# A change to a kernel

A Trainium2 kernel in raw Bass. Each change is traced through the code before it is run; then its result is given, and at the end why.

## The inputs

From the reference program:

~~~python
kernel_name = 'mk_vit_tower_cls_d1_tok_img768_r4_fd944c'
~~~

The reference program's inputs, by name, type and shape:

~~~text
x: float32 [16, 3, 96, 96]
cls_tok: float32 [1, 1, 192]
L0_tok_W: float32 [192, 3, 16, 16]
L0_tok_b: float32 [192]
L0_attn_W_q: float32 [192, 192]
L0_attn_W_k: float32 [192, 192]
L0_attn_W_v: float32 [192, 192]
L0_attn_W_o: float32 [192, 192]
L0_ffn_Wg: float32 [192, 8]
L0_ffn_bg: float32 [8]
L0_ffn_W1: float32 [8, 192, 768]
L0_ffn_b1: float32 [8, 768]
L0_ffn_W2: float32 [8, 768, 192]
L0_ffn_b2: float32 [8, 192]
~~~

## The kernel

This version passes the check below. Parts that the changes do not touch are left out, as marked.

~~~python
import concourse.bass as bass
from concourse import mybir
from contextlib import ExitStack, nullcontext
F32 = mybir.dt.float32
BF16 = mybir.dt.bfloat16
FP16 = mybir.dt.float16
F32R = mybir.dt.float32r
I32 = mybir.dt.int32
U32 = mybir.dt.uint32
ALU = mybir.AluOpType
ACT = mybir.ActivationFunctionType
AX = mybir.AxisListType
IMAGES = 16
SEQ = 37
GROUP = 3
TOK = GROUP * SEQ
N = IMAGES * SEQ
TILES = -(-N // TOK)
ROWS = [min(TOK, N - t * TOK) for t in range(TILES)]
D = 192
DA, DB = 128, D - 128
HEADS, HD = 12, 16
HG = 4
GROUPS = HEADS // HG
KC = 6
E = 8
F = 768
FC = F // 128
EPS = 1e-5
BLK = 128
CAP = -(-N // BLK) * BLK
MAXB = CAP // BLK
SPARE = E * CAP
NB = (2 * N - E) // BLK + E
MINB = -(-2 * N // BLK)
C_TOK, C_IDX, C_GATE, PAY = 256, 257, 259, 261
A_HI, A_LO, B_HI, B_LO, W2_HL = 0, F, 2 * F, 3 * F, 4 * F
WCOLS = 4 * F + FC * 2 * D
EARLY = 6
G0, G1, LG = 0, TOK, 2 * TOK
PC = HD + 1
BLOCK_WARM_UP = 18
WPARTS = 3
FH = F // 2
LAG = 3
T_EXP, T_ROW, T_LIVE, T_COLS = 0, NB, 2 * NB, 2 * NB + 1
class Region:
    def __init__(self, nc, at, end):
        self.nc, self.at, self.end = nc, at, end
    def __call__(self, name, shape, dt=F32):
        size = mybir.dt.size(dt)
        for n in shape[1:]:
            size *= n
        t = self.nc.alloc_sbuf_tensor_at(name, shape, dt, offset=self.at)
        self.at += -(-size // 32) * 32
        assert self.at <= self.end, (name, self.at, self.end)
        return t
def vit_block(nc, patches, w_tok, tok_rows, tok_sel, w_qkv_a, w_qkv_b, rope_cos, rope_sin, mask,
              ident, ident_half, head_mask, w_o_a, w_o_b, w_g_a, w_g_b, iota8, w1_a, w1_bb, w1_b, b1, w2, b2,
              before, ones_half, tok_ids, pad_rows, row_base, block_steps, lower8, block_ids, expert_ids, out):
    xs = nc.dram_tensor("dispatched", (SPARE + BLK, PAY), F32, kind="Internal").ap()
    ctx = ExitStack()
    with ctx:
        def sem(name):
            return ctx.enter_context(nc.semaphore(name))
        bank = [ctx.enter_context(nc.psum_tensor(f"bank{i}", [128, 512], F32)) for i in range(8)]
        slab = ctx.enter_context(nc.sbuf_tensor("slab", [128, (nc.sbuf_bytes_remaining - 64) // 4], F32))
        start = -(-(nc.sbuf_base - slab.shape[1] * 4) // 32) * 32
        top = nc.sbuf_base
        gates_bank = [bank[5]] * (TILES - 2) + [bank[1], bank[2]]
        keep = Region(nc, start, top)
# ... lines 72 to 74 left out
        woa_sb = keep("woa_sb", [DA, D])
        wob_sb = keep("wob_sb", [DB, D])
        wga_sb = keep("wga_sb", [DA, E])
        wgb_sb = keep("wgb_sb", [DB + 1, E])
        iota_sb = keep("iota_sb", [128, E])
        b2_sb = keep("b2_sb", [2 * E, D])
        before_sb = keep("before_sb", [TOK, TOK], BF16)
        onesh_sb = keep("onesh_sb", [TOK, 128], BF16)
        tokids_sb = keep("tokids_sb", [TOK, TILES], U32)
        rowbase_sb = keep("rowbase_sb", [128, E])
        steps_sb = keep("steps_sb", [128, MAXB])
        lower8_sb = keep("lower8_sb", [128, E, E])
        blockids_sb = keep("blockids_sb", [128, NB])
        b1lo_sb = keep("b1lo_sb", [E, F], F32R)
        h = keep("h", [TOK, TILES, D])
        stats = keep("stats", [TOK, TILES, 6])
        mv = keep("mv", [TOK, TILES, 2])
        veps = keep("veps", [TOK, TILES])
        rstd = keep("rstd", [TOK, TILES])
        nhalf = keep("nhalf", [128, 1])
        preload = keep("preload", [128, 1])
        ao_at = keep.at
        ao = keep("ao", [TOK, 2, D])
        aota = keep("aota", [DA, 2, TOK])
        aotb = keep("aotb", [DB, 2, TOK])
# ... lines 100 to 103 left out
        hn2tb = keep("hn2tb", [DB + 1, 2, TOK])
        pay = keep("pay", [TOK, 3, PAY])
        gmax = keep("gmax", [TOK, TILES, 8])
        gidx = keep("gidx", [TOK, TILES, 8], U32)
# ... lines 108 to 120 left out
        blocks = keep("blocks", [128, E])
        ends = keep("ends", [128, E])
        table = keep("table", [128, NB])
        tablei = keep("tablei", [128, T_COLS], I32)
        spent = Region(nc, ao_at, after_ao)
        taken = spent("taken", [2 * E, 3, BLK], F32R)
# ... lines 127 to 129 left out
        raw = [Region(nc, w_at + e * WCOLS * 4, top)(f"raw{e}", [128, WCOLS], F32) for e in range(E)]
        moe = Region(nc, w_at + E * WCOLS * 4, top)
        xin = moe("xin", [BLK, 2, PAY])
        xahi = moe("xahi", [DA, BLK], F32R)
        xalo = moe("xalo", [DA, BLK], F32R)
        xb1 = moe("xb1", [128, BLK], F32R)
        xb2 = moe("xb2", [DB + 2, BLK], F32R)
        scratch = Region(nc, moe.at, top)
        over = scratch("over", [128, E, MAXB])
        blocks8 = scratch("blocks8", [128, E, E])
        passed = scratch("passed", [128, 2, NB, E])
        rest = scratch("rest", [128, E])
        tmp_nb = scratch("tmp_nb", [128, 2, NB])
        hid = moe("hid", [BLK, F])
        hthi = moe("hthi", [128, FC, BLK], F32R)
        htlo = moe("htlo", [128, FC, BLK], F32R)
        y1 = moe("y1", [BLK, D])
        gsel = moe("gsel", [BLK, 2, 2])
        gblk = moe("gblk", [BLK, NB])
        tokblk = moe("tokblk", [BLK, NB], U32)
        early = Region(nc, w_at + EARLY * WCOLS * 4, top)
        wqkva_sb = early("wqkva_sb", [DA, 3 * D])
        wqkvb_sb = early("wqkvb_sb", [DB, 3 * D])
        cos_sb = early("cos_sb", [TOK, D])
        sin_sb = early("sin_sb", [TOK, D])
# ... lines 155 to 220 left out
        scattered = [sem(f"scattered{b}") for b in range(3)]
        out_first = sem("out_first")
        count_done = sem("count_done")
        table_ready = sem("table_ready")
        padded = sem("padded")
        w1_hi = sem("w1_hi")
        w2_hi = sem("w2_hi")
# ... lines 228 to 235 left out
        xt_done = sem("xt_done")
        xhi_ready = sem("xhi_ready")
        xlo_ready = sem("xlo_ready")
        gate_ready = sem("gate_ready")
        l1_done = sem("l1_done")
        gelu_done = sem("gelu_done")
        ht_done = sem("ht_done")
        hthi_ready = sem("hthi_ready")
        htlo_ready = sem("htlo_ready")
        l2_done = sem("l2_done")
        y1_ready = sem("y1_ready")
        y_ready = sem("y_ready")
        added = sem("added")
        fixed = sem("fixed")
        dve_step = sem("dve_step")
        ATTN_LOADS = 16 * 4
        REST_LOADS = 16 * 16
        def blocks_in_use(engine):
            engine.wait_ge(table_ready, 1)
            live = engine.value_load(tablei[0:1, T_LIVE:T_LIVE + 1], min_val=MINB, max_val=NB)
            return lambda b: engine.If(live > b) if b >= MINB else nullcontext()
        def turned_copied(engine, t, g):
            if g < 2:
                engine.wait_ge(pt_act, 2 * t + g + 1)
            else:
                engine.wait_ge(pt_dve, t + 1)
        block = ctx.enter_context(nc.Block())
        @block.sync
        def _(sp):
            for c in range(WPARTS):
                ks = slice(c * KC // WPARTS, (c + 1) * KC // WPARTS)
                sp.dma_start(x_sb[:, 0, ks, :], patches[0][:, ks, :]).then_inc(ld_w[c], 16)
                sp.dma_start(wtok_sb[:, ks, :], w_tok[:, ks, :]).then_inc(ld_w[c], 16)
            sp.dma_start(tokrows_sb[:, :], tok_rows).then_inc(ld_embed, 16)
            sp.dma_start(toksel_sb[:, :], tok_sel).then_inc(ld_embed, 16)
            for t in range(1, TILES):
                sp.dma_start(x_sb[:, t], patches[t]).then_inc(ld_x[t], 16)
            sp.dma_start(ident_sb[:, :], ident).then_inc(ld_const, 16)
            sp.dma_start(identh_sb[:, :], ident_half).then_inc(ld_const, 16)
            for dst, src in ((wqkva_sb, w_qkv_a), (wqkvb_sb, w_qkv_b), (cos_sb, rope_cos), (sin_sb, rope_sin)):
                sp.dma_start(dst[:, :], src).then_inc(ld_attn, 16)
            for dst, src in ((mask_sb, mask), (headmask_sb, head_mask), (woa_sb, w_o_a), (wob_sb, w_o_b),
                             (wga_sb, w_g_a), (wgb_sb, w_g_b), (iota_sb, iota8), (before_sb, before),
                             (onesh_sb, ones_half), (tokids_sb, tok_ids), (rowbase_sb, row_base),
                             (steps_sb, block_steps), (lower8_sb, lower8), (blockids_sb, block_ids), (b2_sb, b2),
                             (expertids_sb, expert_ids)):
                sp.dma_start(dst[:], src).then_inc(ld_rest, 16)
            sp.dma_start(b1raw_sb[:, :], b1).then_inc(b1_raw, 16)
            def load_raw(e):
                sp.dma_start(raw[e][:, A_LO:A_LO + F], w1_a[:, e, :]).then_inc(w_raw[e], 16)
                sp.dma_start(raw[e][0:DB, B_LO:B_LO + F], w1_b[:, e, :]).then_inc(w_raw[e], 16)
                sp.dma_start(raw[e][:, B_HI:B_HI + F], w1_bb[:, e, :]).then_inc(w_raw[e], 16)
                sp.dma_start(raw[e][:, W2_HL:WCOLS].rearrange("p (f c) -> p f c", c=2 * D)[:, :, D:2 * D],
                             w2[:, e, :, :]).then_inc(w_raw[e], 16)
            for e in range(EARLY):
                load_raw(e)
            sp.dma_start(xs.rearrange("(a p) c -> p a c", p=BLK),
                         pad_rows.unsqueeze(1).to_broadcast([BLK, (SPARE + BLK) // BLK, PAY])).then_inc(padded, 16)
            sp.dma_start(out[N:N + BLK, :], pad_rows[:, 0:D]).then_inc(out_first, 16)
            sp.wait_ge(early_free, 1)
            for e in range(EARLY, E):
                load_raw(e)
            for t in range(TILES):
                n = ROWS[t]
                sp.wait_ge(h2_ready, t + 1)
                sp.dma_start(out[t * TOK:t * TOK + n, :], h[0:n, t, :]).then_inc(out_first, 16)
            sp.wait_ge(table_ready, 1)
            for b in range(3):
                sp.wait_ge(scattered[b], 32 * (TILES // 3))
            used = blocks_in_use(sp)
            for b in range(NB):
                with used(b):
                    row = sp.value_load(tablei[0:1, T_ROW + b:T_ROW + b + 1], min_val=0, max_val=SPARE)
                    if b >= 2:
                        sp.wait_ge(xt_done, b - 1)
                        sp.wait_ge(gate_ready, b - 1)
                    sp.dma_start(xin[:, b % 2, :], xs[bass.ds(row, BLK), :]).then_inc(xin_ld[b % 2], 16)
        @block.gpsimd
        def _(pool):
            def root(t, rnd):
                n = ROWS[t]
                pool.wait_ge(veps_ready, rnd * TILES + t + 1)
                nc.gpsimd.tensor_tensor(rstd[0:n, t:t + 1], veps[0:n, t:t + 1], nhalf[0:n, :], ALU.pow)\
                    .then_inc(rstd_ready, 1)
            def split_w2(e):
                pool.wait_ge(w2_hi, e + 1)
                hl = we[:, e, W2_HL:WCOLS].rearrange("p (f c) -> p f c", c=2 * D)
                whole = raw[e][:, W2_HL:WCOLS].rearrange("p (f c) -> p f c", c=2 * D)
                nc.gpsimd.tensor_tensor(hl[:, :, D:2 * D], whole[:, :, D:2 * D], hl[:, :, 0:D], ALU.subtract)\
                    .then_inc(lo_pool, 1)
            def split_w1(e):
                pool.wait_ge(w1_hi, e + 1)
                nc.gpsimd.tensor_tensor(we[:, e, A_LO:A_LO + F], raw[e][:, A_LO:A_LO + F], we[:, e, A_HI:A_HI + F],
                                        ALU.subtract)
                nc.gpsimd.tensor_tensor(we[0:DB, e, B_LO:B_LO + F], raw[e][0:DB, B_LO:B_LO + F],
                                        we[0:DB, e, B_HI:B_HI + F], ALU.subtract).then_inc(lo_pool, 1)
            def bias_rows(e0, e1):
                if e1 > EARLY:
                    pool.wait_ge(early_free, 1)
                pool.dma_start(we[DB:DB + 1, e0:e1, B_LO:B_LO + F], b1[e0:e1, :]).then_inc(b1_rows, 16)
                pool.dma_start(we[DB + 1:DB + 2, e0:e1, B_LO:B_LO + F], b1lo_sb[e0:e1, :]).then_inc(b1_rows, 16)
            def dispatch(t):
                n = ROWS[t]
                pool.wait_ge(row_ready, t + 1)
                if t == 0:
                    pool.wait_ge(padded, 16)
                for j in range(2):
                    pool.indirect_dma_start(xs, bass.IndirectOffsetOnAxis(ap=rowu[0:n, t, j:j + 1], axis=0),
                                            pay[0:n, t % 3, :], None).then_inc(scattered[t % 3], 16)
            pool.wait_ge(fixed, 1)
            nc.gpsimd.memset(vp[:, :, :, HD:HD + 1], 1.0).then_inc(ones_ready, 1)
            for t in range(TILES):
                root(t, 0)
            for t in range(TILES):
                n = ROWS[t]
                pool.wait_ge(rope_ready, t + 1)
                nc.gpsimd.tensor_tensor(qk[0:n, t, :], ropec[0:n, t % 2, :], ropes[0:n, t % 2, :], ALU.add)\
                    .then_inc(qk_ready, 1)
            pool.wait_ge(b1_lo, 1)
            bias_rows(0, EARLY)
            for i in range(TILES + 1):
                if i >= LAG:
# ... lines 358 to 360 left out
                if 1 <= i < EARLY:
                    split_w1(i - 1)
                    split_w2(i - 1)
            root(TILES - 2, 1)
            bias_rows(EARLY, E)
            split_w2(EARLY - 1)
            root(TILES - 1, 1)
            dispatch(TILES - 3)
            dispatch(TILES - 2)
            dispatch(TILES - 1)
            for e in range(EARLY, E):
                split_w2(e)
            pool.wait_ge(out_first, 16 * (TILES + 1))
            used = blocks_in_use(pool)
            for b in range(NB):
                with used(b):
                    pool.wait_ge(y_ready, b + 1)
                    pool.wait_ge(gate_ready, b + 1)
                    pool.indirect_dma_start(out, bass.IndirectOffsetOnAxis(ap=tokblk[:, b:b + 1], axis=0),
                                            y[:, b % 2, :], None, compute_op=ALU.add).then_inc(added, 16)
                    pool.wait_ge(added, 16 * (b + 1))
        @block.tensor
        def _(pe):
            mm = nc.tensor.matmul
            tr = nc.tensor.transpose
            for t in range(TILES):
                n = ROWS[t]
                if t >= 1:
                    pe.wait_ge(ld_x[t], 16)
                for k in range(KC):
                    if t == 0 and k * WPARTS % KC == 0:
                        pe.wait_ge(ld_w[k * WPARTS // KC], 32)
                    mm(bank[t][0:n, 0:D], x_sb[:, t, k, 0:n], wtok_sb[:, k, :], start=(k == 0), stop=False)
                if t == 0:
                    pe.wait_ge(ld_embed, 32)
                mm(bank[t][0:n, 0:D], toksel_sb[:, t * TOK:t * TOK + n], tokrows_sb[:, :], start=False, stop=True)\
                    .then_inc(embed_done, 1)
            def turn(src, bk, n, t):
                tr(bk[0:DA, 0:n], src[0:n, t, 0:DA], ident_sb[0:n, 0:n])
                return tr(bk[0:DB, 128:128 + n], src[0:n, t, DA:D], ident_sb[0:n, 0:n])
            def normal_t(t):
                pe.wait_ge(hn_ready, t + 1)
                pe.wait_ge(h_copied, min(TILES, 5 + t))
                if t >= 2:
                    pe.wait_ge(hnt_copied, t - 1)
                turn(hn, bank[4 + t % 2], ROWS[t], t).then_inc(hnt_done, 1)
            def project(t):
                n, b = ROWS[t], t % 2
# ... lines 409 to 438 left out
            def scores(t, groups):
# ... lines 440 to 442 left out
                for g in groups:
# ... lines 444 to 450 left out
                    mm(o, q, k, start=True, stop=False)
                    mm(o, identh_sb[0:n, 0:n], mask_sb[0:n, 0:n].unsqueeze(1).to_broadcast([n, HG, n]),
                       start=False, stop=True).then_inc(s_done, 1)
            def probs_t(t, groups):
# ... lines 455 to 481 left out
            def attended_t(t):
                pe.wait_ge(ao_ready, t + 1)
                b = t % 2
                n = ROWS[t]
                tr(bank[7][0:DA, 0:n], ao[0:n, b, 0:DA], ident_sb[0:n, 0:n])
                tr(bank[7][0:DB, TOK:TOK + n], ao[0:n, b, DA:D], ident_sb[0:n, 0:n]).then_inc(aot_done, 1)
            def out_project(t):
                n, b = ROWS[t], t % 2
                pe.wait_ge(aot_copied, t + 1)
                mm(bank[7][0:n, 2 * TOK:2 * TOK + D], aota[:, b, 0:n], woa_sb[:, :], start=True, stop=False)
                mm(bank[7][0:n, 2 * TOK:2 * TOK + D], aotb[:, b, 0:n], wob_sb[:, :], start=False, stop=True)\
                    .then_inc(wo_done, 1)
            def gates_t(t):
                n = ROWS[t]
                pe.wait_ge(hn_ready, TILES + t + 1)
                if 1 <= t < TILES - 2:
                    pe.wait_ge(row_ready, t)
                tr(gates_bank[t][0:DA, G0:G0 + n], pay[0:n, t % 3, 0:DA], ident_sb[0:n, 0:n])
                tr(gates_bank[t][0:DB, G1:G1 + n], pay[0:n, t % 3, DA:D], ident_sb[0:n, 0:n]).then_inc(hnt_done, 1)
            def logits(t):
                n, b = ROWS[t], t % 2
                pe.wait_ge(hnt_copied, TILES + t + 1)
                mm(gates_bank[t][0:n, LG:LG + E], hn2ta[:, b, 0:n], wga_sb[:, :], start=True, stop=False)
                mm(gates_bank[t][0:n, LG:LG + E], hn2tb[:, b, 0:n], wgb_sb[:, :], start=False, stop=True)\
                    .then_inc(lg_done, 1)
            def ranks(t):
                n = ROWS[t]
                pe.wait_ge(chosen_ready, t + 1)
                o = gates_bank[t][0:n, LG:LG + E]
                last = mm(o, before_sb[0:n, 0:n], member[0:n, t, :], start=True, stop=(t == 0))
                for u in range(t):
                    last = mm(o, onesh_sb[0:ROWS[u], 0:n], member[0:ROWS[u], u, :], start=False, stop=(u == t - 1))
                last.then_inc(rank_done, 1)
# ... lines 515 to 556 left out
            last.then_inc(count_done, 1)
            pe.wait_ge(table_ready, 1)
            def block_t(b):
                pe.wait_ge(xin_ld[b % 2], 16 * (b // 2 + 1))
                if b >= 1:
                    pe.wait_ge(xlo_ready, b)
                tr(bank[0][:, 0:BLK], xin[:, b % 2, 0:DA], ident_sb[:, :])
                tr(bank[0][:, BLK:2 * BLK], xin[:, b % 2, DA:2 * DA], ident_sb[:, :]).then_inc(xt_done, 1)
            def layer1(b, expert):
                pe.wait_ge(xlo_ready, b + 1)
                for hf in range(2):
                    if b >= 1:
                        pe.wait_ge(gelu_done, 2 * b - 1 + hf)
                    parts = ((xahi, A_HI), (xalo, A_HI), (xahi, A_LO), (xb1, B_HI), (xb2, B_LO))
                    for i, (x, c) in enumerate(parts):
                        rows = x.shape[0]
                        w = we[0:rows, bass.ds(expert, 1), c + hf * FH:c + hf * FH + FH].rearrange("p e c -> p (e c)")
                        last = mm(bank[1 + hf][:, 0:FH], x[:, :], w, start=(i == 0), stop=(i == 4))
                    last.then_inc(l1_done, 1)
            def hidden_t(b):
                for q, (f0, f1) in enumerate(((0, 4), (4, FC))):
                    pe.wait_ge(gelu_done, 2 * b + 2)
                    if b >= 1:
                        pe.wait_ge(htlo_ready, 2 * b - 1 + q)
                    for f in range(f0, f1):
                        last = tr(bank[3 + q][:, (f - f0) * 128:(f - f0) * 128 + 128], hid[:, f * 128:f * 128 + 128],
                                  ident_sb[:, :])
                    last.then_inc(ht_done, 1)
# ... lines 585 to 598 left out
            def expert_of(b):
                return pe.value_load(tablei[0:1, T_EXP + b:T_EXP + b + 1], min_val=0, max_val=E - 1)
# ... lines 601 to 626 left out
        def _(act):
            fn = nc.scalar.activation
            def copy_normal_t(t, da, dbuf, rnd, bk, c0, c1):
                n = ROWS[t]
                act.wait_ge(hnt_done, rnd * TILES + t + 1)
                fn(da, bk[0:DA, c0:c0 + n], ACT.Copy)
                fn(dbuf, bk[0:DB, c1:c1 + n], ACT.Copy).then_inc(hnt_copied, 1)
# ... lines 634 to 637 left out
            def first_t(t):
                if t == 0:
                    act.wait_ge(embed_done, TILES)
                if t >= 2:
                    act.wait_ge(v_done, t - 1)
                copy_normal_t(t, hnta[:, t % 2, 0:ROWS[t]], hntb[:, t % 2, 0:ROWS[t]], 0, bank[4 + t % 2],
                              0, 128)
            def v_parts(t):
                n, b = ROWS[t], t % 2
                act.wait_ge(v_done, t + 1)
                fn(vp[0:n, t, :, 0:HD], bank[2 + b][0:n, 0:D].rearrange("p (h d) -> p h d", d=HD), ACT.Copy)\
                    .then_inc(v_ready, 1)
# ... lines 650 to 653 left out
            def copy_q(t):
                n, b = ROWS[t], t % 2
                act.wait_ge(qkt_done, t + 1)
                if t >= 2:
                    act.wait_ge(s_done, GROUPS * (t - 1))
                fn(qta[:, b, 0:n], bank[6][0:DA, 0:n], ACT.Copy)
                fn(qtb[:, b, 0:n], bank[6][0:DB, 2 * TOK:2 * TOK + n], ACT.Copy).then_inc(qt_copied, 1)
# ... lines 661 to 673 left out
            def turned(t, g):
                n, b = ROWS[t], t % 2
                i = GROUPS * t + g
                act.wait_ge(pt_done, i + 1)
                if t >= 2:
                    act.wait_ge(pv_done, t - 1)
                fn(pt[0:n, b, HG * g:HG * g + HG, 0:n],
                   bank[3 + i % 2][0:n, 0:HG * TOK].rearrange("p (h s) -> p h s", s=TOK)[:, :, 0:n], ACT.Copy)\
                    .then_inc(pt_act, 1)
            def copy_attended(t):
                n, b = ROWS[t], t % 2
                act.wait_ge(aot_done, t + 1)
                if t >= 2:
                    act.wait_ge(wo_done, t - 1)
                fn(aota[:, b, 0:n], bank[7][0:DA, 0:n], ACT.Copy)
                fn(aotb[:, b, 0:n], bank[7][0:DB, TOK:TOK + n], ACT.Copy).then_inc(aot_copied, 1)
            def copy_second(t):
                n, b = ROWS[t], t % 2
                if t >= 2:
                    act.wait_ge(lg_done, t - 1)
                copy_normal_t(t, hn2ta[:, b, 0:n], hn2tb[0:DB, b, 0:n], 1, gates_bank[t], G0, G1)
            def gate_exp(t):
                n = ROWS[t]
                act.wait_ge(gneg_ready, t + 1)
                fn(gexp[0:n, t, :], gmax[0:n, t, :], ACT.Exp, bias=gneg[0:n, t:t + 1],
                   accum_out=gsum[0:n, t:t + 1]).then_inc(gexp_ready, 1)
            def round_w1(e):
                act.wait_ge(w_raw[e], 64)
                fn(we[:, e, A_HI:A_HI + F], raw[e][:, A_LO:A_LO + F], ACT.Copy)
                fn(we[:, e, B_HI:B_HI + F], raw[e][:, B_HI:B_HI + F], ACT.Copy).then_inc(w1_hi, 1)
            def round_w2(e):
                act.wait_ge(w_raw[e], 64)
                hl = we[:, e, W2_HL:WCOLS].rearrange("p (f c) -> p f c", c=2 * D)
                whole = raw[e][:, W2_HL:WCOLS].rearrange("p (f c) -> p f c", c=2 * D)
                fn(hl[:, :, 0:D], whole[:, :, D:2 * D], ACT.Copy).then_inc(w2_hi, 1)
# ... lines 709 to 745 left out
            def tokens_high(b):
                act.wait_ge(xt_done, b + 1)
                if b >= 1:
                    act.wait_ge(l1_done, 2 * b)
                fn(xahi[:, :], bank[0][:, 0:BLK], ACT.Copy)
                fn(xb1[:, :], bank[0][:, BLK:2 * BLK], ACT.Copy)
                fn(xb2[0:DB, :], bank[0][0:DB, BLK:2 * BLK], ACT.Copy).then_inc(xhi_ready, 1)
            def gelu(b, halves=(0, 1)):
                for hf in halves:
                    act.wait_ge(l1_done, 2 * b + hf + 1)
                    if b >= 1:
                        act.wait_ge(ht_done, 2 * b)
                    else:
                        act.wait_ge(table_ready, 1)
                    fn(hid[:, hf * FH:hf * FH + FH], bank[1 + hf][:, 0:FH], ACT.Gelu).then_inc(gelu_done, 1)
            def hidden_high(b):
                for q, (f0, f1) in enumerate(((0, 4), (4, FC))):
                    act.wait_ge(ht_done, 2 * b + q + 1)
                    if b >= 1:
                        act.wait_ge(l2_done, b)
                    fn(hthi[:, f0:f1, :], bank[3 + q][:, 0:(f1 - f0) * 128].rearrange("p (f s) -> p f s", s=128),
                       ACT.Copy).then_inc(hthi_ready, 1)
            def output_cross(b):
                act.wait_ge(l2_done, b + 1)
                act.wait_ge(gate_ready, b + 1)
                if b >= 1:
                    act.wait_ge(y_ready, b)
                fn(y1[:, :], bank[6 + b % 2][:, D:2 * D], ACT.Copy, scale=gblk[:, b:b + 1]).then_inc(y1_ready, 1)
# ... lines 774 to 790 left out
        def _(dve):
            v = nc.vector
            steps = [0]
            def step(ins):
                steps[0] += 1
                ins.then_inc(dve_step, 1)
                dve.wait_ge(dve_step, steps[0])
            def norm_stats(t):
                n = ROWS[t]
                step(v.bn_stats(stats[0:n, t, :], h[0:n, t, :]))
                step(v.bn_aggr(mv[0:n, t, :], stats[0:n, t, :]))
                v.tensor_scalar(veps[0:n, t:t + 1], mv[0:n, t, 1:2], EPS, None, ALU.add).then_inc(veps_ready, 1)
            def norm_apply(t, rnd):
                n = ROWS[t]
                c = slice(t, t + 1)
                dve.wait_ge(rstd_ready, rnd * TILES + t + 1)
                if rnd == 0:
                    v.tensor_scalar(hn[0:n, t, :], h[0:n, t, :], mv[0:n, t, 0:1], rstd[0:n, c], ALU.subtract,
                                    ALU.mult).then_inc(hn_ready, 1)
                    return
                if t >= 3:
                    dve.wait_ge(scattered[t % 3], 32 * (t // 3))
                v.tensor_scalar(pay[0:n, t % 3, 0:D], h[0:n, t, :], mv[0:n, t, 0:1], rstd[0:n, c], ALU.subtract,
                                ALU.mult)
                v.tensor_copy(pay[0:n, t % 3, C_TOK:C_TOK + 1].bitcast(U32), tokids_sb[0:n, t:t + 1])
                v.tensor_scalar(pay[0:n, t % 3, D:D + DB], h[0:n, t, DA:D], mv[0:n, t, 0:1], rstd[0:n, c],
                                ALU.subtract, ALU.mult).then_inc(hn_ready, 1)
            v.memset(nhalf[:, :], -0.5).then_inc(fixed, 1)
            v.memset(hn2tb[DB:DB + 1, :, :], 1.0).then_inc(fixed, 1)
            def split_w1(e):
                dve.wait_ge(w1_hi, e + 1)
                v.tensor_tensor(we[:, e, A_LO:A_LO + F], raw[e][:, A_LO:A_LO + F], we[:, e, A_HI:A_HI + F],
                                ALU.subtract)
                v.tensor_tensor(we[0:DB, e, B_LO:B_LO + F], raw[e][0:DB, B_LO:B_LO + F],
                                we[0:DB, e, B_HI:B_HI + F], ALU.subtract).then_inc(lo_dve, 1)
            for t in range(TILES + 1):
                if t < TILES:
# ... lines 828 to 831 left out
            dve.wait_ge(ld_rest, REST_LOADS)
            step(v.tensor_copy(b2hi_sb[:, :], b2_sb[:, :]))
            v.scalar_tensor_tensor(out=b2hl_sb[:, :], in0=b2hi_sb[:, :].bitcast(F32), scalar=expertids_sb[:, 0:1],
                                   in1=b2_sb[:, :], op0=ALU.mult, op1=ALU.add).then_inc(b2_split, 1)
            dve.wait_ge(b1_raw, 16)
            step(v.tensor_copy(b1hi_sb[:, :], b1raw_sb[:, :]))
            v.tensor_tensor(b1lo_sb[:, :], b1raw_sb[:, :], b1hi_sb[:, :], ALU.subtract).then_inc(b1_lo, 1)
            def rope(t):
                n, b = ROWS[t], t % 2
# ... lines 841 to 844 left out
                v.tensor_tensor(ropec[0:n, b, :].rearrange("p (a c) -> p a c", a=2), x,
                                cos_sb[0:n, :].unsqueeze(1).to_broadcast([n, 2, D]), ALU.mult)
                x = bank[6 + b][0:n, 0:2 * D].rearrange("p (c s) -> p c s", s=2)
                turned = ropes[0:n, b, :].rearrange("p (c s) -> p c s", s=2)
                sn = sin_sb[0:n, :].rearrange("p (c s) -> p c s", s=2)
                for a in range(2):
                    for s in range(2):
                        cs = slice(a * D // 2, (a + 1) * D // 2)
                        last = v.tensor_tensor(turned[:, cs, s], x[:, cs, 1 - s], sn[:, :, s], ALU.mult)
                last.then_inc(rope_ready, 1)
            def spread_k(t):
# ... lines 856 to 860 left out
                if t >= 2:
                    dve.wait_ge(s_done, GROUPS * (t - 1))
                v.tensor_tensor(kbda[:, b, :, 0:n], bank[6][0:DA, TOK:TOK + n].unsqueeze(1).to_broadcast([DA, 8, n]),
                                headmask_sb[0:DA, :].unsqueeze(2).to_broadcast([DA, 8, n]), ALU.mult)
                v.tensor_tensor(kbdb[:, b, :, 0:n],
                                bank[6][0:DB, 3 * TOK:3 * TOK + n].unsqueeze(1).to_broadcast([DB, 4, n]),
                                headmask_sb[0:DB, 0:4].unsqueeze(2).to_broadcast([DB, 4, n]), ALU.mult)\
                    .then_inc(kbd_ready, 1)
            def scores_max(t, groups):
                n, b = ROWS[t], t % 2
                for g in groups:
                    hs = slice(HG * g, HG * g + HG)
                    dve.wait_ge(s_done, GROUPS * t + g + 1)
                    if t >= 2:
                        dve.wait_ge(p_ready, GROUPS * (t - 2) + g + 1)
                    s = bank[g][0:n, 0:HG * TOK].rearrange("p (h s) -> p h s", s=TOK)[:, :, 0:n]
                    v.tensor_reduce(sneg[0:n, b, hs], s, AX.X, ALU.max, negate=True).then_inc(max_ready, 1)
            def turned(t, g):
                n, b = ROWS[t], t % 2
                i = GROUPS * t + g
                dve.wait_ge(pt_done, i + 1)
                if t >= 2:
                    dve.wait_ge(pv_done, t - 1)
                v.tensor_copy(pt[0:n, b, HG * g:HG * g + HG, 0:n],
                              bank[3 + i % 2][0:n, 0:HG * TOK].rearrange("p (h s) -> p h s", s=TOK)[:, :, 0:n])\
                    .then_inc(pt_dve, 1)
            def norm_out(t):
                n, b = ROWS[t], t % 2
                dve.wait_ge(pv_done, t + 1)
                if t >= 2:
                    dve.wait_ge(aot_done, t - 1)
                o = bank[7][0:n, 0:HEADS * PC].rearrange("p (h d) -> p h d", d=PC)
                a = ao[0:n, b, :].rearrange("p (h d) -> p h d", d=HD)
                step(v.reciprocal(rsum[0:n, b, :], o[:, :, HD]))
                v.tensor_tensor(a, o[:, :, 0:HD],
                                rsum[0:n, b, :].unsqueeze(2).to_broadcast([n, HEADS, HD]), ALU.mult)\
                    .then_inc(ao_ready, 1)
            def residual(t):
                n = ROWS[t]
                dve.wait_ge(wo_done, t + 1)
                v.tensor_tensor(h[0:n, t, :], bank[7][0:n, 2 * TOK:2 * TOK + D], h[0:n, t, :], ALU.add)\
                    .then_inc(h2_ready, 1)
            def second_stats(t):
                dve.wait_ge(h2_ready, t + 1)
                norm_stats(t)
            def choose(t):
                n, b = ROWS[t], t % 2
                lg = gates_bank[t][0:n, LG:LG + E]
                dve.wait_ge(lg_done, t + 1)
                step(v.max(gmax[0:n, t, :], lg))
                v.tensor_scalar(gneg[0:n, t:t + 1], gmax[0:n, t, 0:1], -1.0, None, ALU.mult).then_inc(gneg_ready, 1)
                step(v.max_index(gidx[0:n, t, :], gmax[0:n, t, :], lg))
                step(v.tensor_copy(pay[0:n, t % 3, C_IDX:C_IDX + 2], gidx[0:n, t, 0:2]))
                for j in range(2):
                    last = v.tensor_scalar(chosen[0:n, t, j, :], iota_sb[0:n, :],
                                           pay[0:n, t % 3, C_IDX + j:C_IDX + j + 1], None, ALU.is_equal)
                step(last)
                v.tensor_tensor(member[0:n, t, :], chosen[0:n, t, 0, :], chosen[0:n, t, 1, :], ALU.add)\
                    .then_inc(chosen_ready, 1)
                dve.wait_ge(gexp_ready, t + 1)
                step(v.reciprocal(grec[0:n, t:t + 1], gsum[0:n, t:t + 1]))
                v.tensor_scalar(pay[0:n, t % 3, C_GATE:C_GATE + 2], gexp[0:n, t, 0:2], grec[0:n, t:t + 1], None,
                                ALU.mult)
            def rows(t):
                n, b = ROWS[t], t % 2
                dve.wait_ge(rank_done, t + 1)
                step(v.tensor_tensor(rowof[0:n, t, :], gates_bank[t][0:n, LG:LG + E], rowbase_sb[0:n, :], ALU.add))
                step(v.tensor_tensor(rowsel[0:n, b, :, :], chosen[0:n, t, :, :],
                                     rowof[0:n, t, :].unsqueeze(1).to_broadcast([n, 2, E]), ALU.mult))
                step(v.tensor_reduce(rowf[0:n, t, :], rowsel[0:n, b, :, :], AX.X, ALU.add))
                v.tensor_copy(rowu[0:n, t, :], rowf[0:n, t, :]).then_inc(row_ready, 1)
            dve.wait_ge(ld_attn, ATTN_LOADS)
# ... lines 933 to 936 left out
            for i in range(TILES + 1):
# ... lines 938 to 947 left out
                if i >= LAG + 1:
                    rows(i - LAG - 1)
                if i >= 2:
                    residual(i - 2)
# ... lines 952 to 964 left out
            second_stats(TILES - 1)
            rows(TILES - 3)
            norm_apply(TILES - 1, 1)
            choose(TILES - 2)
            rows(TILES - 2)
            choose(TILES - 1)
            rows(TILES - 1)
            dve.wait_ge(count_done, 1)
            step(v.tensor_tensor(over[:, :, :], bank[0][:, 0:E].unsqueeze(2).to_broadcast([128, E, MAXB]),
                                 steps_sb[:, :].unsqueeze(1).to_broadcast([128, E, MAXB]), ALU.is_gt))
            step(v.tensor_reduce(blocks[:, :], over[:, :, :], AX.X, ALU.add))
            v.tensor_scalar(rest[:, :], blocks[:, :], -float(BLK), float(CAP), ALU.mult, ALU.add)
            step(v.tensor_tensor(blocks8[:, :, :], lower8_sb[:, :, :],
                                 blocks[:, :].unsqueeze(1).to_broadcast([128, E, E]), ALU.mult))
            step(v.tensor_reduce(ends[:, :], blocks8[:, :, :], AX.X, ALU.add))
            step(v.tensor_tensor(passed[:, 0, :, :], blockids_sb[:, :].unsqueeze(2).to_broadcast([128, NB, E]),
                                 ends[:, :].unsqueeze(1).to_broadcast([128, NB, E]), ALU.is_ge))
            step(v.tensor_tensor(passed[:, 1, :, :], passed[:, 0, :, :],
                                 rest[:, :].unsqueeze(1).to_broadcast([128, NB, E]), ALU.mult))
            step(v.tensor_reduce(tmp_nb[:, :, :], passed[:, :, :, :], AX.X, ALU.add))
            step(v.scalar_tensor_tensor(out=tmp_nb[:, 1, :], in0=blockids_sb[:, :], scalar=float(BLK),
                                        in1=tmp_nb[:, 1, :], op0=ALU.mult, op1=ALU.add))
            v.tensor_scalar(table[:, :], tmp_nb[:, 0, :], float(E - 1), None, ALU.min)
            v.tensor_copy(tablei[:, T_LIVE:T_LIVE + 1], ends[:, E - 1:E])
            v.tensor_scalar(tablei[:, T_EXP:T_EXP + NB], tmp_nb[:, 0, :], float(E - 1), None, ALU.min)
            v.tensor_scalar(tablei[:, T_ROW:T_ROW + NB], tmp_nb[:, 1, :], float(SPARE), None, ALU.min)\
                .then_inc(table_ready, 1)
            for e in range(EARLY - 1, E):
                split_w1(e)
            def tokens_low(b):
                dve.wait_ge(xhi_ready, b + 1)
                v.tensor_tensor(xalo[:, :], bank[0][:, 0:BLK], xahi[:, :], ALU.subtract)
                v.tensor_tensor(xb1[DB:128, :], bank[0][DB:128, BLK:2 * BLK], xb1[DB:128, :], ALU.subtract)\
                    .then_inc(xlo_ready, 1)
            def block_gates(b):
                x = xin[:, b % 2, :]
                dve.wait_ge(xin_ld[b % 2], 16 * (b // 2 + 1))
                v.tensor_scalar(taken[:, b % 3, :], expertids_sb[:, 2:2 + BLK], table[0:2 * E, b:b + 1], None, ALU.is_equal)
                v.tensor_copy(tokblk[:, b:b + 1], x[:, C_TOK:C_TOK + 1].bitcast(U32))
                step(v.scalar_tensor_tensor(out=gsel[:, b % 2, :], in0=x[:, C_IDX:C_IDX + 2],
                                            scalar=table[:, b:b + 1], in1=x[:, C_GATE:C_GATE + 2],
                                            op0=ALU.is_equal, op1=ALU.mult))
                v.tensor_tensor(gblk[:, b:b + 1], gsel[:, b % 2, 0:1], gsel[:, b % 2, 1:2], ALU.add)\
                    .then_inc(gate_ready, 1)
            def hidden_low(b):
                for q, (f0, f1) in enumerate(((0, 4), (4, FC))):
                    dve.wait_ge(hthi_ready, 2 * b + q + 1)
                    v.tensor_tensor(htlo[:, f0:f1, :],
                                    bank[3 + q][:, 0:(f1 - f0) * 128].rearrange("p (f s) -> p f s", s=128),
                                    hthi[:, f0:f1, :], ALU.subtract).then_inc(htlo_ready, 1)
            def output(b):
                dve.wait_ge(y1_ready, b + 1)
                if b >= 2:
                    dve.wait_ge(added, 16 * (b - 1))
                v.scalar_tensor_tensor(out=y[:, b % 2, :], in0=bank[6 + b % 2][:, 0:D], scalar=gblk[:, b:b + 1],
                                       in1=y1[:, :], op0=ALU.mult, op1=ALU.add).then_inc(y_ready, 1)
            block_gates(0)
            tokens_low(0)
            block_gates(1)
            tokens_low(1)
            used = blocks_in_use(dve)
            for b in range(NB):
                with used(b):
                    hidden_low(b)
                    if b + 2 < NB:
                        with used(b + 2):
                            block_gates(b + 2)
                            tokens_low(b + 2)
                    output(b)
def constants():
    import numpy as np
    bf16 = mybir.dt.np(BF16)
    i = np.arange(D // 2, dtype=np.float64)
    theta = 10000.0 ** (-2.0 * i / D)
    m_theta = np.repeat(np.arange(1, SEQ + 1, dtype=np.float64)[:, None] * theta[None, :], 2, axis=-1)
    pos = np.arange(TOK) % SEQ
    sign = np.where(np.arange(D) % 2 == 0, -1.0, 1.0)
    img = np.arange(TOK) // SEQ
    allowed = (img[:, None] == img[None, :]) & (pos[None, :] <= pos[:, None])
    tok = np.arange(N)
    pad = np.zeros((BLK, PAY), np.float32)
    pad[:, C_TOK] = np.arange(N, N + BLK, dtype=np.uint32).view(np.float32)
    return {
        "tok_sel": np.stack([tok % SEQ != 0, tok % SEQ == 0]).astype(np.float32),
        "rope_cos": np.cos(m_theta).astype(np.float32)[pos] * np.float32(HD ** -0.25),
        "rope_sin": (np.sin(m_theta).astype(np.float32)[pos] * sign).astype(np.float32) * np.float32(HD ** -0.25),
        "mask": np.where(allowed, 0.0, -1e30).astype(bf16),
        "ident": np.eye(128, dtype=np.float32),
        "ident_half": np.eye(128, dtype=np.float32).astype(bf16),
        "head_mask": (np.arange(128)[:, None] // HD == np.arange(8)[None, :]).astype(np.float32),
        "iota8": np.tile(np.arange(E, dtype=np.float32), (128, 1)),
        "before": (np.arange(TOK)[:, None] < np.arange(TOK)[None, :]).astype(np.float32).astype(bf16),
        "ones_half": np.ones((TOK, 128), np.float32).astype(bf16),
        "tok_ids": (np.arange(TILES)[None, :] * TOK + np.arange(TOK)[:, None]).astype(np.uint32),
        "pad_rows": pad,
        "row_base": np.tile(CAP * np.arange(E, dtype=np.float32), (128, 1)),
        "block_steps": np.tile(BLK * np.arange(MAXB, dtype=np.float32), (128, 1)),
        "lower8": np.tile(np.tril(np.ones((E, E), np.float32))[None], (128, 1, 1)),
        "expert_ids": np.concatenate([np.repeat([0.0, -1.0], E)[:, None], np.zeros((2 * E, 1)),
                                      np.tile(np.tile(np.arange(E), 2)[:, None], (1, BLK))], axis=1).astype(np.float32),
        "block_ids": np.tile(np.arange(NB, dtype=np.float32), (128, 1)),
    }
def laid_out(x, cls_tok, L0_tok_W, L0_tok_b, L0_attn_W_q, L0_attn_W_k, L0_attn_W_v, L0_attn_W_o, L0_ffn_Wg,
             L0_ffn_bg, L0_ffn_W1, L0_ffn_b1, L0_ffn_W2, L0_ffn_b2):
    import numpy as np
    a = [np.asarray(v) for v in (x, cls_tok, L0_tok_W, L0_tok_b, L0_attn_W_q, L0_attn_W_k, L0_attn_W_v, L0_attn_W_o,
                                 L0_ffn_Wg, L0_ffn_bg, L0_ffn_W1, L0_ffn_b1, L0_ffn_W2, L0_ffn_b2)]
    x, cls_tok, wt, bt, wq, wk, wv, wo, wg, bg, w1, b1, w2, b2 = a
    p = 16
    g = x.shape[2] // p
    cols = np.zeros((TILES * TOK, KC * 128), x.dtype).reshape(TILES * TOK, -1)
    body = x.reshape(IMAGES, 3, g, p, g, p).transpose(0, 2, 4, 1, 3, 5).reshape(IMAGES, g * g, -1)
    cols[:N].reshape(IMAGES, SEQ, -1)[:, 1:] = body
    wqkv = np.concatenate([wq.T, wk.T, wv.T], axis=1)
    return {
        "patches": cols.reshape(TILES, TOK, KC, 128).transpose(0, 3, 2, 1),
        "w_tok": wt.reshape(D, KC, 128).transpose(2, 1, 0),
        "tok_rows": np.stack([bt, cls_tok.reshape(D)]),
        "w_qkv_a": wqkv[:DA], "w_qkv_b": wqkv[DA:],
        "w_o_a": wo.T[:DA], "w_o_b": wo.T[DA:],
        "w_g_a": wg[:DA], "w_g_b": np.concatenate([wg[DA:], bg[None]]),
        "w1_a": w1[:, :DA].transpose(1, 0, 2), "w1_b": w1[:, DA:].transpose(1, 0, 2),
        "w1_bb": np.concatenate([w1[:, DA:], w1[:, DA:]], axis=1).transpose(1, 0, 2),
        "b1": b1,
        "w2": w2.reshape(E, FC, 128, D).transpose(2, 0, 1, 3),
        "b2": np.concatenate([b2, b2]),
    }
_INS = ["patches", "w_tok", "tok_rows", "tok_sel", "w_qkv_a", "w_qkv_b", "rope_cos", "rope_sin", "mask", "ident",
        "ident_half", "head_mask", "w_o_a", "w_o_b", "w_g_a", "w_g_b", "iota8", "w1_a", "w1_bb", "w1_b", "b1", "w2",
        "b2", "before", "ones_half", "tok_ids", "pad_rows", "row_base", "block_steps", "lower8", "block_ids", "expert_ids"]
def kernel(**inputs):
    import numpy as np
    import concourse.bacc as bacc
    from concourse.bass_utils import run_bass_kernel_spmd
    nc = bacc.Bacc("TRN2", target_bir_lowering=False, num_devices=1)
    given = {**constants(), **laid_out(**inputs)}
    arrays, args = {}, []
    for name in _INS:
        a = np.ascontiguousarray(given[name])
        arrays[f"in_{name}"] = a
        args.append(nc.dram_tensor(f"in_{name}", a.shape, mybir.dt.from_np(a.dtype), kind="ExternalInput").ap())
    out = nc.dram_tensor("out_y", (N + BLK, D), F32, kind="ExternalOutput").ap()
    vit_block(nc, *args, out)
    r = run_bass_kernel_spmd(nc, [arrays], core_ids=[0])
    return r.results[0]["out_y"][:N].reshape(IMAGES, SEQ, D)
~~~

## The check

Each version is built for the chip and then run in the instruction-level simulator with its race detector on. The run must end, and the outputs must be finite and agree with the reference within bounds. A version can fail by a data race, a semaphore race, a deadlock, NaN or inf, wrong values, a read of memory that it has not written, or a refusal by the build. The simulator fills memory that was never written with NaN and refuses most reads of bytes that still belong to an earlier tile. The race detector takes semaphore waits and drains, with what follows from them, as order. Queue order serves between TensorE's matmuls and transposes, except in the row-tile case below; on another engine it does not order a compute instruction's write after an earlier compute instruction's read, whatever the distance. It also counts as data races, when nothing orders them, two engines on one PSUM bank and 32-partition quadrant, reads included; two matmuls from different row tiles of one tiling mode into one bank and quadrant; and two Pool instructions in which different Q7 cores both read or both write the same 16 partitions, the cores being counted from each operand's start partition. A wait on an engine's compute instruction covers its earlier compute instructions. Most reads of SBUF or PSUM bytes last written under another tensor's name are refused, padding included.

## Change 1, to the kernel above

~~~diff
--- before.py
+++ after.py
@@ -43,7 +43,8 @@
 WPARTS = 3
 FH = F // 2
 LAG = 3
-T_EXP, T_ROW, T_LIVE, T_COLS = 0, NB, 2 * NB, 2 * NB + 1
+NB2 = NB + NB % 2
+T_EXP, T_ROW, T_TURN, T_LIVE, T_END, T_COLS = 0, NB, 2 * NB, 3 * NB, 3 * NB + 1, 3 * NB + 3
 class Region:
     def __init__(self, nc, at, end):
         self.nc, self.at, self.end = nc, at, end
@@ -84,7 +85,7 @@
         rowbase_sb = keep("rowbase_sb", [128, E])
         steps_sb = keep("steps_sb", [128, MAXB])
         lower8_sb = keep("lower8_sb", [128, E, E])
-        blockids_sb = keep("blockids_sb", [128, NB])
+        blockids_sb = keep("blockids_sb", [128, NB2 + 2 * NB])
         b1lo_sb = keep("b1lo_sb", [E, F], F32R)
         h = keep("h", [TOK, TILES, D])
         stats = keep("stats", [TOK, TILES, 6])
@@ -139,6 +140,9 @@
         blocks8 = scratch("blocks8", [128, E, E])
         passed = scratch("passed", [128, 2, NB, E])
         rest = scratch("rest", [128, E])
+        same = scratch("same", [128, NB])
+        inuse = scratch("inuse", [128, NB2])
+        finals = scratch("finals", [128, 2])
         tmp_nb = scratch("tmp_nb", [128, 2, NB])
         hid = moe("hid", [BLK, F])
         hthi = moe("hthi", [128, FC, BLK], F32R)
@@ -245,7 +249,8 @@
         l2_done = sem("l2_done")
         y1_ready = sem("y1_ready")
         y_ready = sem("y_ready")
-        added = sem("added")
+        added = [sem(f"added{b}") for b in range(2)]
+        turns_ready = sem("turns_ready")
         fixed = sem("fixed")
         dve_step = sem("dve_step")
         ATTN_LOADS = 16 * 4
@@ -289,9 +294,9 @@
                              w2[:, e, :, :]).then_inc(w_raw[e], 16)
             for e in range(EARLY):
                 load_raw(e)
-            sp.dma_start(xs.rearrange("(a p) c -> p a c", p=BLK),
-                         pad_rows.unsqueeze(1).to_broadcast([BLK, (SPARE + BLK) // BLK, PAY])).then_inc(padded, 16)
-            sp.dma_start(out[N:N + BLK, :], pad_rows[:, 0:D]).then_inc(out_first, 16)
+            for s in range(2):
+                rows = xs.rearrange("(a p) c -> p a c", p=BLK)[:, s::2, :]
+                sp.dma_start(rows, pad_rows[:, s:s + 1, :].to_broadcast([BLK, rows.shape[1], PAY])).then_inc(padded, 16)
             sp.wait_ge(early_free, 1)
             for e in range(EARLY, E):
                 load_raw(e)
@@ -338,10 +343,12 @@
                 n = ROWS[t]
                 pool.wait_ge(row_ready, t + 1)
                 if t == 0:
-                    pool.wait_ge(padded, 16)
+                    pool.wait_ge(padded, 32)
                 for j in range(2):
                     pool.indirect_dma_start(xs, bass.IndirectOffsetOnAxis(ap=rowu[0:n, t, j:j + 1], axis=0),
                                             pay[0:n, t % 3, :], None).then_inc(scattered[t % 3], 16)
+            for s in range(2):
+                pool.dma_start(out[N + s * BLK:N + s * BLK + BLK, :], pad_rows[:, s, 0:D]).then_inc(added[s], 16)
             pool.wait_ge(fixed, 1)
             nc.gpsimd.memset(vp[:, :, :, HD:HD + 1], 1.0).then_inc(ones_ready, 1)
             for t in range(TILES):
@@ -370,15 +377,23 @@
             dispatch(TILES - 1)
             for e in range(EARLY, E):
                 split_w2(e)
-            pool.wait_ge(out_first, 16 * (TILES + 1))
+            pool.wait_ge(out_first, 16 * TILES)
             used = blocks_in_use(pool)
+            pool.wait_ge(turns_ready, 1)
+            ends_at = [pool.value_load(tablei[0:1, T_END + s:T_END + s + 1], min_val=16 * (MINB // 2),
+                                       max_val=8 * NB2 + 16) for s in range(2)]
             for b in range(NB):
                 with used(b):
+                    if b >= 1:
+                        turn = pool.value_load(tablei[0:1, T_TURN + b:T_TURN + b + 1], min_val=16, max_val=8 * NB2 + 16)
                     pool.wait_ge(y_ready, b + 1)
                     pool.wait_ge(gate_ready, b + 1)
+                    if b >= 1:
+                        pool.wait_ge(added[(b - 1) % 2], turn)
                     pool.indirect_dma_start(out, bass.IndirectOffsetOnAxis(ap=tokblk[:, b:b + 1], axis=0),
-                                            y[:, b % 2, :], None, compute_op=ALU.add).then_inc(added, 16)
-                    pool.wait_ge(added, 16 * (b + 1))
+                                            y[:, b % 2, :], None, compute_op=ALU.add).then_inc(added[b % 2], 16)
+            for s in range(2):
+                pool.wait_ge(added[s], ends_at[s])
         @block.tensor
         def _(pe):
             mm = nc.tensor.matmul
@@ -977,18 +992,26 @@
             step(v.tensor_tensor(blocks8[:, :, :], lower8_sb[:, :, :],
                                  blocks[:, :].unsqueeze(1).to_broadcast([128, E, E]), ALU.mult))
             step(v.tensor_reduce(ends[:, :], blocks8[:, :, :], AX.X, ALU.add))
-            step(v.tensor_tensor(passed[:, 0, :, :], blockids_sb[:, :].unsqueeze(2).to_broadcast([128, NB, E]),
+            step(v.tensor_tensor(passed[:, 0, :, :], blockids_sb[:, 0:NB].unsqueeze(2).to_broadcast([128, NB, E]),
                                  ends[:, :].unsqueeze(1).to_broadcast([128, NB, E]), ALU.is_ge))
             step(v.tensor_tensor(passed[:, 1, :, :], passed[:, 0, :, :],
                                  rest[:, :].unsqueeze(1).to_broadcast([128, NB, E]), ALU.mult))
             step(v.tensor_reduce(tmp_nb[:, :, :], passed[:, :, :, :], AX.X, ALU.add))
-            step(v.scalar_tensor_tensor(out=tmp_nb[:, 1, :], in0=blockids_sb[:, :], scalar=float(BLK),
+            step(v.scalar_tensor_tensor(out=tmp_nb[:, 1, :], in0=blockids_sb[:, 0:NB], scalar=float(BLK),
                                         in1=tmp_nb[:, 1, :], op0=ALU.mult, op1=ALU.add))
             v.tensor_scalar(table[:, :], tmp_nb[:, 0, :], float(E - 1), None, ALU.min)
             v.tensor_copy(tablei[:, T_LIVE:T_LIVE + 1], ends[:, E - 1:E])
             v.tensor_scalar(tablei[:, T_EXP:T_EXP + NB], tmp_nb[:, 0, :], float(E - 1), None, ALU.min)
             v.tensor_scalar(tablei[:, T_ROW:T_ROW + NB], tmp_nb[:, 1, :], float(SPARE), None, ALU.min)\
                 .then_inc(table_ready, 1)
+            dve.wait_ge(table_ready, 1)
+            v.tensor_scalar(inuse[:, :], blockids_sb[:, 0:NB2], ends[:, E - 1:E], None, ALU.is_lt)
+            step(v.tensor_tensor(same[:, 1:NB], table[:, 1:NB], table[:, 0:NB - 1], ALU.is_equal))
+            step(v.tensor_tensor(same[:, 1:NB], same[:, 1:NB], blockids_sb[:, NB2 + NB + 1:NB2 + 2 * NB], ALU.mult))
+            v.tensor_tensor(tablei[:, T_TURN + 1:T_TURN + NB], blockids_sb[:, NB2 + 1:NB2 + NB], same[:, 1:NB],
+                            ALU.subtract)
+            step(v.tensor_reduce(finals[:, :], inuse[:, :].rearrange("p (c s) -> p s c", s=2), AX.X, ALU.add))
+            v.tensor_scalar(tablei[:, T_END:T_END + 2], finals[:, :], 16.0, 16.0, ALU.mult, ALU.add).then_inc(turns_ready, 1)
             for e in range(EARLY - 1, E):
                 split_w1(e)
             def tokens_low(b):
@@ -1015,7 +1038,7 @@
             def output(b):
                 dve.wait_ge(y1_ready, b + 1)
                 if b >= 2:
-                    dve.wait_ge(added, 16 * (b - 1))
+                    dve.wait_ge(added[b % 2], 16 * (b // 2 + 1))
                 v.scalar_tensor_tensor(out=y[:, b % 2, :], in0=bank[6 + b % 2][:, 0:D], scalar=gblk[:, b:b + 1],
                                        in1=y1[:, :], op0=ALU.mult, op1=ALU.add).then_inc(y_ready, 1)
             block_gates(0)
@@ -1042,8 +1065,10 @@
     img = np.arange(TOK) // SEQ
     allowed = (img[:, None] == img[None, :]) & (pos[None, :] <= pos[:, None])
     tok = np.arange(N)
-    pad = np.zeros((BLK, PAY), np.float32)
-    pad[:, C_TOK] = np.arange(N, N + BLK, dtype=np.uint32).view(np.float32)
+    pad = np.zeros((BLK, 2, PAY), np.float32)
+    pad[:, :, C_TOK] = np.arange(N, N + 2 * BLK, dtype=np.uint32).reshape(2, BLK).T.copy().view(np.float32)
+    nth = np.arange(NB)
+    turn = np.where(nth >= 1, 16 * ((nth - 1) // 2 + 2), 0)
     return {
         "tok_sel": np.stack([tok % SEQ != 0, tok % SEQ == 0]).astype(np.float32),
         "rope_cos": np.cos(m_theta).astype(np.float32)[pos] * np.float32(HD ** -0.25),
@@ -1062,7 +1087,7 @@
         "lower8": np.tile(np.tril(np.ones((E, E), np.float32))[None], (128, 1, 1)),
         "expert_ids": np.concatenate([np.repeat([0.0, -1.0], E)[:, None], np.zeros((2 * E, 1)),
                                       np.tile(np.tile(np.arange(E), 2)[:, None], (1, BLK))], axis=1).astype(np.float32),
-        "block_ids": np.tile(np.arange(NB, dtype=np.float32), (128, 1)),
+        "block_ids": np.tile(np.concatenate([np.arange(NB2), turn, np.full(NB, 16)]).astype(np.float32), (128, 1)),
     }
 def laid_out(x, cls_tok, L0_tok_W, L0_tok_b, L0_attn_W_q, L0_attn_W_k, L0_attn_W_v, L0_attn_W_o, L0_ffn_Wg,
              L0_ffn_bg, L0_ffn_W1, L0_ffn_b1, L0_ffn_W2, L0_ffn_b2):
@@ -1103,7 +1128,7 @@
         a = np.ascontiguousarray(given[name])
         arrays[f"in_{name}"] = a
         args.append(nc.dram_tensor(f"in_{name}", a.shape, mybir.dt.from_np(a.dtype), kind="ExternalInput").ap())
-    out = nc.dram_tensor("out_y", (N + BLK, D), F32, kind="ExternalOutput").ap()
+    out = nc.dram_tensor("out_y", (N + 2 * BLK, D), F32, kind="ExternalOutput").ap()
     vit_block(nc, *args, out)
     r = run_bass_kernel_spmd(nc, [arrays], core_ids=[0])
     return r.results[0]["out_y"][:N].reshape(IMAGES, SEQ, D)
~~~

### Trace

1. Hunks in order.
 - Constants: NB2 and new `tablei` columns T_TURN and T_END; T_LIVE moves.
 - `blockids_sb` is widened.
 - Scratch gains `same`, `inuse`, `finals`.
 - `added` becomes two semaphores, and `turns_ready` is new.
 - SP pads `xs` with two DMAs, and its write of the pad rows of `out` is removed.
 - Pool: `padded` is waited at 32. Two DMAs write pad rows of `out` on `added[s]`. `out_first` is waited at 16*TILES. Each block after block 0 waits on a register-held `turn`, and there are two closing waits.
 - DVE: turns and ends are computed, and `output` waits on `added[b % 2]`.
 - Host: pad rows, `block_ids` and `out_y` grow.

2. Numbers. N = 592, TOK = 111, TILES = 6, CAP = 640, MAXB = 5, SPARE = 5120. NB = 1176//128 + 8 = 17, MINB = 10, NB2 = 18. T_ROW = 17, T_TURN = 34, T_LIVE = 51, T_END = 52, T_COLS = 54. `block_ids` has 18 + 17 + 17 = 52 columns, which is NB2 + 2*NB. The turn slice 19:35, the sixteens slice 36:52 and `same[:, 1:17]` each hold 16 elements.

3. Padding of `xs`. 5248 rows make 41 groups. `s::2` gives 21 and 20 groups, and `rows.shape[1]` follows. Both DMAs add 16 and `wait_ge(padded, 32)` needs both. Pad tokens are 592..847, and `out` has 848 rows, so no index leaves it. The expression `.reshape(2, BLK).T.copy().view` has shape (128, 2), as the assignment needs.

4. Do the scratch tensors collide with `hid`? `over` 160, `blocks8` 256, `passed` 1088 and `rest` 32 give 1536 bytes. `same` then lies at 1536..1632, `inuse` at 1632..1728 and `finals` at 1728..1760, inside the second half of `hid`. The new DVE reads come after `table_ready`, and ACT also waits on that for gelu(0). But gelu(0) first needs `l1_done`. Its PE producer needs `xlo_ready` 1, which `tokens_low(0)` raises later in the DVE stream. A wait on it covers the earlier DVE instructions, so no overlap is left.

5. DVE hazards. `dve.wait_ge(table_ready, 1)` orders the write of `table` before its read in `same`. Each later read of `same` follows a `step`. `inuse` is written one instruction ahead of a stepped one, so that wait covers it. `finals` is stepped before `T_END` is written. The new two-input operands are SBUF tensors starting at partition 0, so no quadrant mismatch arises. `table_ready` stays at 1, so the added wait is met by its only producer.

6. Ranges. `turn` for b = 16 is 16*(7+2) = 144, below 160. For b = 1 it is 32, or 16 when the expert repeats. The end value with 10 live blocks is 5*16 + 16 = 96, at least 80. With 17 live blocks the even side is 9*16 + 16 = 160, equal to the maximum. Pool reads these after `turns_ready`. Different columns of `tablei` are written after `table_ready` than the ones other engines read then.

7. Steady state, b = 6. `output(6)` waits `added[0] >= 64`: pad, 0, 2 and 4 all landed. Pool's `y_ready >= 7` carries that. With a new expert `turn` = 16*(5//2 + 2) = 64 on `added[1]`: pad, 1, 3, 5. With the same expert it is 48: pad, 1, 3. Block 3 was already complete before block 5 was issued, because `output(5)` waited for it. Thus only blocks 5 and 6 overlap. One expert's blocks contain different tokens, and only its last block can hold pads, so the accumulates touch disjoint rows. For the last block, b = 16, the same reasoning gives 144 or 128. `y[:, b % 2]` is reused only after block b-2 has landed.

8. First trips. The old code issued the pad write on SP with `out_first` and Pool waited `16 * (TILES + 1)`. Now Pool waits `16 * TILES`, which covers only the six row writes. The pad writes are `pool.dma_start(out[N + s * BLK:...]).then_inc(added[s], 16)`. What waits for them before block 0? At b = 0 the code waits `y_ready`, `gate_ready` and nothing on `added`, so block 0 is issued with `then_inc(added[0], 16)` while no wait has established that pad 0 completed. `output(0)` and `output(1)` do not wait on `added` either (`if b >= 2`).

9. b = 1. At least ten blocks over eight experts force repeats. With about 148 rows per expert, blocks 0 and 1 may share expert 0. Then `turn` = 32 - 16 = 16 and Pool runs `pool.wait_ge(added[0], 16)`. Two DMAs can supply that count: pad 0 and block 0. This is the case warned of in the Trainium skill's "DMA: Bandwidth & Descriptors": two DMAs in flight on one semaphore can meet a threshold with mixed increments. At b = 2 with the same expert, `wait_ge(added[1], 16)` faces pad 1 and block 1 likewise. With a new expert the threshold 32 needs both and is sound.

10. Could later Pool DMAs close it? SP waits all three `scattered` semaphores, and those DMAs were issued on Pool after the pads. The same page says SWDGE posts on all 16 engines and that an increment lands after that engine's earlier writes. On silicon this supports the pads having landed. It is however an inference across different semaphores. The checker is stated to take semaphore waits and drains, with what follows from them, and no wait names the pad increments before the second producer starts. Whether its account includes this inference is the main uncertainty.

11. The same gap bears on data. Block 1 of expert 0 lies in group 1, and its unused rows add into 720..847, which pad 1 writes. Nothing waits `added[1] >= 16` before it. Block 0 touches pad rows only if expert 0 has fewer than 128 rows. With a full block 0, the ambiguous wait at b = 1 comes before this accumulate is issued.

12. Deadlock is excluded. `output(2)` needs 32 on `added[0]`, supplied by pad 0 and block 0. Block 0 does not need `output(2)`. The final waits equal the totals. Space grows by 128 + 64 bytes in `keep`, and the full total cannot be formed from the printed lines.

13. Weighing. Arithmetic, scratch reuse and the steady-state order close. What remains is the start: pad DMAs and the first accumulates share `added[s]` without a wait between them, and the register wait of 16 can be met by either. That wait is met before the pad-row data conflict of block 1. The forecast is a semaphore race, tempered by the increment ordering in step 10.

Verdict before the run: it fails with a semaphore race (chance of passing: 45 in 100).

### Result

The version passed the check. It also gave the right result on a Trainium2 chip.

## Why change 1 passed

A near version failed with a semaphore race:

~~~text
SemaphoreRace: Pool (I-734) waits for semaphore $186 added1 >= 1, which can be met part-way through Pool (I-720) (incremented it to 16): on hardware the wait may pass before all of it has landed.
~~~

From that version to this one (the hunks that bear on the fault; 2 others are left out):

~~~diff
--- before.py
+++ after.py
@@ -350,4 +348,6 @@
                     pool.indirect_dma_start(xs, bass.IndirectOffsetOnAxis(ap=rowu[0:n, t, j:j + 1], axis=0),
                                             pay[0:n, t % 3, :], None).then_inc(scattered[t % 3], 16)
+            for s in range(2):
+                pool.dma_start(out[N + s * BLK:N + s * BLK + BLK, :], pad_rows[:, s, 0:D]).then_inc(added[s], 16)
             pool.wait_ge(fixed, 1)
             nc.gpsimd.memset(vp[:, :, :, HD:HD + 1], 1.0).then_inc(ones_ready, 1)
@@ -378,13 +378,13 @@
             for e in range(EARLY, E):
                 split_w2(e)
-            pool.wait_ge(out_first, 16 * (TILES + 1))
+            pool.wait_ge(out_first, 16 * TILES)
             used = blocks_in_use(pool)
             pool.wait_ge(turns_ready, 1)
             ends_at = [pool.value_load(tablei[0:1, T_END + s:T_END + s + 1], min_val=16 * (MINB // 2),
-                                       max_val=8 * NB2) for s in range(2)]
+                                       max_val=8 * NB2 + 16) for s in range(2)]
             for b in range(NB):
                 with used(b):
                     if b >= 1:
-                        turn = pool.value_load(tablei[0:1, T_TURN + b:T_TURN + b + 1], min_val=1, max_val=8 * NB2)
+                        turn = pool.value_load(tablei[0:1, T_TURN + b:T_TURN + b + 1], min_val=16, max_val=8 * NB2 + 16)
                     pool.wait_ge(y_ready, b + 1)
                     pool.wait_ge(gate_ready, b + 1)
@@ -1039,5 +1039,5 @@
                 dve.wait_ge(y1_ready, b + 1)
                 if b >= 2:
-                    dve.wait_ge(added[b % 2], 16 * (b // 2))
+                    dve.wait_ge(added[b % 2], 16 * (b // 2 + 1))
                 v.scalar_tensor_tensor(out=y[:, b % 2, :], in0=bank[6 + b % 2][:, 0:D], scalar=gblk[:, b:b + 1],
                                        in1=y1[:, :], op0=ALU.mult, op1=ALU.add).then_inc(y_ready, 1)
@@ -1069,5 +1069,5 @@
     pad[:, :, C_TOK] = np.arange(N, N + 2 * BLK, dtype=np.uint32).reshape(2, BLK).T.copy().view(np.float32)
     nth = np.arange(NB)
-    turn = np.where(nth >= 1, 16 * ((nth - 1) // 2 + 1), 0)
+    turn = np.where(nth >= 1, 16 * ((nth - 1) // 2 + 2), 0)
     return {
         "tok_sel": np.stack([tok % SEQ != 0, tok % SEQ == 0]).astype(np.float32),
@@ -1088,5 +1088,5 @@
         "expert_ids": np.concatenate([np.repeat([0.0, -1.0], E)[:, None], np.zeros((2 * E, 1)),
                                       np.tile(np.tile(np.arange(E), 2)[:, None], (1, BLK))], axis=1).astype(np.float32),
-        "block_ids": np.tile(np.concatenate([np.arange(NB2), turn, np.minimum(turn - 1, 16)]).astype(np.float32), (128, 1)),
+        "block_ids": np.tile(np.concatenate([np.arange(NB2), turn, np.full(NB, 16)]).astype(np.float32), (128, 1)),
     }
 def laid_out(x, cls_tok, L0_tok_W, L0_tok_b, L0_attn_W_q, L0_attn_W_k, L0_attn_W_v, L0_attn_W_o, L0_ffn_Wg,
~~~

The place most easily broken is the relaxed wait `pool.wait_ge(added[(b - 1) % 2], turn)` when two neighbouring blocks share an expert. The near version gave b = 1 and b = 2 a full turn of 16 and subtracted `np.minimum(turn - 1, 16)`, that is 15, leaving 1. The message shows this: `added1 >= 1`, met part-way through I-720, likely block 1's accumulate, with I-734 likely the wait before block 2.

The rule is in the message and the DMA skill page: only a full multiple of 16 means that a DMA has landed.

The new lines put one pad-row DMA on each `added[s]`, raise the turn to `16 * ((nth - 1) // 2 + 2)` and subtract 16. The lowest wait is now 16, which the pad DMA alone supplies.

Block 0 or 1 cannot mix into that count. The pads are issued on Pool before every `dispatch`. SP waits `scattered[b]` at `32 * (TILES // 3)` = 64, and `xin_ld` and then `y_ready` follow from it. By the skill page every SWDGE DMA posts on all 16 engines, and each post lands after that engine's earlier writes. The pads have therefore landed before block 0 is issued. That the checker credits exactly this chain is likely, as no message says so. Later blocks are held by `dve.wait_ge(added[b % 2], 16 * (b // 2 + 1))`.

The trace in hindsight. Step 10 went wrong. It found the closing chain from the pads through `scattered` to block 0 and then called it an "inference across different semaphores" that the checker might not take. The printed order closes it: `pool.dma_start(out[N + s * BLK:...` precedes all dispatches, `sp.wait_ge(scattered[b], 32 * (TILES // 3))` needs the full 64, and Pool waits `y_ready` before block 0. The skill page's strongly ordered increment covers an engine's earlier writes across its queues, so a different semaphore does not weaken the chain.

Step 8's claim that no wait establishes pad 0's completion, step 9's two suppliers for the count of 16 and step 11's unguarded pad rows all fall by the same chain. Step 13 then ranked a fault that step 10 had answered. The passing version has neither the semaphore fault nor the data fault. The arithmetic of steps 2, 4, 6, 7 and 12 recounts correctly.

To carry over. When a wait on a DMA semaphore is lowered to let one DMA stay in flight, check that every value it can take, the first trips included, is a multiple of 16. Then follow completion waits on later Pool-issued DMAs before calling two producers unordered.
